# A change to a kernel

A Trainium2 kernel in Tile for eight cores. Each change is traced through the code before it is run; then its result is given, and at the end why.

## The inputs

From the reference program:

~~~python
kernel_name = 'mk_xattn_ffn_d1_seqx_r4_57e658'
~~~

The reference program's inputs, by name, type and shape, before any split over the cores:

~~~text
x: bfloat16 [4, 512, 256]
ctx_1024: bfloat16 [4, 1601, 256]
L0_xattn_Wq: bfloat16 [256, 256]
L0_xattn_bq: bfloat16 [256]
L0_xattn_Wk: bfloat16 [256, 256]
L0_xattn_bk: bfloat16 [256]
L0_xattn_Wv: bfloat16 [256, 256]
L0_xattn_bv: bfloat16 [256]
L0_xattn_Wo: bfloat16 [256, 256]
L0_xattn_bo: bfloat16 [256]
L0_ffn_gate_w: bfloat16 [8, 256]
L0_ffn_w_up: bfloat16 [8, 768, 256]
L0_ffn_w_down: bfloat16 [8, 256, 384]
L0_ffn_sg_gate: bfloat16 [384, 256]
L0_ffn_sg_up: bfloat16 [384, 256]
L0_ffn_sg_down: bfloat16 [256, 384]
~~~

## The kernel

This version passes the check below.

~~~python
from concourse import bass, mybir
from concourse.masks import make_identity
F32 = mybir.dt.float32
BF = mybir.dt.bfloat16
I32 = mybir.dt.int32
ACTF = mybir.ActivationFunctionType
ALU = mybir.AluOpType
def input_shard_spec():
    b = ("core_a", "core_b")
    return {"x": (b, None, None), "ctx_1024": (b, None, None)}
def kernel(tc, ins, outs):
    nc = tc.nc
    out = outs[0]
    x_d = ins["x"]
    ctx_d = ins["ctx_1024"]
    import contextlib
    with contextlib.ExitStack() as st:
        cst = st.enter_context(tc.sbuf_pool(name="cst", bufs=1))
        wk = st.enter_context(tc.sbuf_pool(name="wk", bufs=2))
        hp = st.enter_context(tc.sbuf_pool(name="hp", bufs=3))
        po = st.enter_context(tc.psum_pool(name="po", bufs=1))
        pa = contextlib.ExitStack()
        ps = pa.enter_context(tc.psum_pool(name="ps", bufs=3))
        ET = mybir.EngineType
        startup = contextlib.ExitStack()
        startup.enter_context(tc.manual_schedule(engines={ET.Pool, ET.PE, ET.DVE, ET.Activation}))
        warm = cst.tile([128, 512], BF, name="warm")
        nc.vector.memset(warm[:], 0.0)
        par_v = nc.vector.snap(nc.vector.partition_id() & 1)
        xa = cst.tile([128, 2, 2, 256], BF, name="xa")
        nc.sync.dma_start(out=xa[:], in_=x_d[0].rearrange("(t p two) d -> p t two d", t=2, p=128, two=2))
        ctxT = cst.tile([128, 2, 512], BF, name="ctxT")
        wnat = {}
        def load_w(n, eng):
            t = cst.tile([128, 2, 256], BF, name="nat" + n)
            eng.dma_start(out=t[:], in_=ins["L0_xattn_" + n].rearrange("(c p) d -> p c d", p=128))
            wnat[n] = t
        load_w("Wk", nc.sync)
        load_w("Wq", nc.sync)
        load_w("Wv", nc.sync)
        nc.sync.dma_start_transpose(out=ctxT[:], in_=ctx_d[0, 0:512, :])
        bqkv = cst.tile([128, 3, 2], BF, name="bqkv")
        bo_bc = cst.tile([128, 256], BF, name="bo_bc")
        gate_n = cst.tile([8, 256], BF, name="gate_n")
        WoT = cst.tile([128, 2, 256], BF, name="WoT")
        nc.sync.dma_start_transpose(out=WoT[:], in_=ins["L0_xattn_Wo"][:, :])
        nc.sync.dma_start(out=bo_bc[:], in_=ins["L0_xattn_bo"][None, :].to_broadcast([128, 256]))
        nc.sync.dma_start(out=gate_n[:], in_=ins["L0_ffn_gate_w"][:, :])
        def load_b(i, n):
            nc.gpsimd.dma_start(out=bqkv[:, i, :], in_=ins["L0_xattn_" + n].rearrange("(c p) -> p c", p=128))
        acw = cst.tile([128, 1], F32, name="acw")
        nc.vector.memset(acw[:], 0.0)
        nc.scalar.activation(out=acw[:], in_=acw[:], func=ACTF.Exp)
        hm = cst.tile([128, 8], F32, name="hm")
        nc.gpsimd.memset(hm[:], 1.0)
        nc.gpsimd.affine_select(out=hm[:], in_=hm[:], compare_op=ALU.is_ge, fill=0.0, base=0,
                                pattern=[[-16, 8]], channel_multiplier=1)
        nc.gpsimd.affine_select(out=hm[:], in_=hm[:], compare_op=ALU.is_ge, fill=0.0, base=15,
                                pattern=[[16, 8]], channel_multiplier=-1)
        hmB = cst.tile([128, 8, 128], BF, name="hmB")
        nc.vector.tensor_copy(out=hmB[:], in_=hm[:].unsqueeze(2).to_broadcast([128, 8, 128]))
        ident = cst.tile([128, 128], BF, name="ident")
        make_identity(nc, ident[:])
        mhalf = cst.tile([128, 2], F32, name="mhalf")
        nc.gpsimd.memset(mhalf[:], -0.5)
        load_b(0, "bk")
        load_b(1, "bq")
        M01 = cst.tile([128, 2, 64], BF, name="M01")
        nc.gpsimd.memset(M01[:], 1.0)
        nc.gpsimd.affine_select(out=M01[:], in_=M01[:], compare_op=ALU.is_ge, fill=0.0, base=0,
                                pattern=[[1, 2], [2, 64]], channel_multiplier=-1)
        PT = [cst.tile([128, 16, 256], BF, name="PT0"), cst.tile([128, 16, 512], BF, name="PT1")]
        V1 = cst.tile([128, 4, 16, 17], BF, name="V1")
        nc.vector.memset(V1[:, :, :, 16:17], 1.0)
        wg, wu, wd = [], [], []
        guT = cst.tile([128, 2, 384], BF, name="sgT")
        uuT = cst.tile([128, 2, 384], BF, name="suT")
        ddT = cst.tile([128, 3, 256], BF, name="sdT")
        nc.sync.dma_start_transpose(out=guT[:], in_=ins["L0_ffn_sg_gate"][:, :])
        nc.sync.dma_start_transpose(out=uuT[:], in_=ins["L0_ffn_sg_up"][:, :])
        nc.sync.dma_start_transpose(out=ddT[:], in_=ins["L0_ffn_sg_down"][:, :])
        wg.append(guT[:, :, :]); wu.append(uuT[:, :, :]); wd.append(ddT[:, :, :])
        upv = ins["L0_ffn_w_up"].rearrange("e r d -> (e r) d")
        dnv = ins["L0_ffn_w_down"].rearrange("e r d -> (e r) d")
        for e in range(0, 8, 2):
            upT = cst.tile([128, 2, 1536], BF, name=f"upT{e}")
            dnT = cst.tile([128, 3, 512], BF, name=f"dnT{e}")
            nc.sync.dma_start_transpose(out=upT[:], in_=upv[e * 768:(e + 2) * 768, :])
            nc.sync.dma_start_transpose(out=dnT[:], in_=dnv[e * 256:(e + 2) * 256, :])
            for k in range(2):
                wg.append(upT[:, :, k * 768:k * 768 + 384])
                wu.append(upT[:, :, k * 768 + 384:k * 768 + 768])
                wd.append(dnT[:, :, k * 256:(k + 1) * 256])
        def layernorm(src, dst, tag):
            mv = wk.tile([128, 2], F32, name="mv", tag="mv" + tag)
            st6 = wk.tile([128, 6], F32, name="st", tag="st" + tag)
            nc.vector.bn_stats(out=st6[:], in_=src)
            yield
            nc.vector.bn_aggr(out=mv[:], in_=st6[:])
            ve = wk.tile([128, 1], F32, name="ve", tag="ve" + tag)
            nc.vector.tensor_scalar(out=ve[:], in0=mv[:, 1:2], scalar1=1e-5, scalar2=None, op0=ALU.add)
            rstd = wk.tile([128, 1], F32, name="rstd", tag="rs" + tag)
            nc.gpsimd.tensor_tensor(out=rstd[:], in0=ve[:], in1=mhalf[:, 0:1], op=ALU.pow)
            yield
            nc.vector.tensor_scalar(out=dst, in0=src, scalar1=mv[:, 0:1], scalar2=rstd[:],
                                    op0=ALU.subtract, op1=ALU.mult)
            yield
        pw = ps.tile([128, 512], F32, name="pw", tag="s")
        def fill(n):
            for _ in range(n):
                nc.tensor.matmul(pw[:], warm[:, 0:128], warm[:], start=True, stop=True)
        WT = {"Wo": WoT}
        def wtrans(n, eng):
            p = ps.tile([128, 2, 256], BF, name="ptr", tag="s")
            for c in range(2):
                for o in range(2):
                    nc.tensor.transpose(p[:, c, o * 128:(o + 1) * 128], wnat[n][:, o, c * 128:(c + 1) * 128], ident[:])
            t = cst.tile([128, 2, 256], BF, name="T" + n)
            if eng is nc.scalar:
                nc.scalar.copy(out=t[:], in_=p[:])
            else:
                nc.vector.tensor_copy(out=t[:], in_=p[:])
            WT[n] = t
        KT = cst.tile([128, 2, 512], BF, name="KT")
        QTs = cst.tile([128, 2, 2, 128], BF, name="QTs")
        QTm = cst.tile([128, 2, 2, 8, 128], BF, name="QTm")
        b32 = cst.tile([128, 2, 2], F32, name="b32")
        def kproj(o):
            p = ps.tile([128, 512], F32, name="pk", tag="s")
            for c in range(2):
                nc.tensor.matmul(p[:], WT["Wk"][:, c, o * 128:(o + 1) * 128], ctxT[:, c, :], start=c == 0, stop=c == 1)
            nc.scalar.activation(out=KT[:, o, :], in_=p[:], func=ACTF.Identity, bias=b32[:, 0, o:o + 1])
        v_t = {}
        def vevac(kt2, eng):
            (eng.copy if eng is nc.scalar else eng.tensor_copy)(
                out=V1[:, 2 * kt2:2 * kt2 + 2, :, 0:16], in_=v_t[kt2][:].rearrange("p k (h d) -> p k h d", h=16))
        def vproj(kt2):
            p = (po if kt2 else ps).tile([128, 2, 256], F32, name="pv", tag="m" if kt2 else "s")
            for k in range(2):
                kt = kt2 * 2 + k
                for c in range(2):
                    nc.tensor.matmul(p[:, k, :], ctxT[:, c, kt * 128:(kt + 1) * 128], WT["Wv"][:, c, :], start=c == 0, stop=c == 1)
            v_t[kt2] = p
        xn = cst.tile([128, 2, 256], BF, name="xn")
        xnT = cst.tile([128, 2, 2, 128], BF, name="xnT")
        xsel = [xa[:, t, bass.ds(par_v, 1), :][:, 0, :] for t in range(2)]
        pq = [None, None]
        def xtrans(t):
            p = (po if t else ps).tile([128, 2, 128], BF, name="pxt", tag="m" if t else "s")
            for c in range(2):
                nc.tensor.transpose(p[:, c, :], xn[:, t, c * 128:(c + 1) * 128], ident[:])
            nc.vector.tensor_copy(out=xnT[:, t, :, :], in_=p[:])
        def qproj(t):
            pq[t] = (po if t else ps).tile([128, 2, 128], F32, name="pq", tag="m" if t else "s")
            for o in range(2):
                for c in range(2):
                    nc.tensor.matmul(pq[t][:, o, :], WT["Wq"][:, c, o * 128:(o + 1) * 128], xnT[:, t, c, :], start=c == 0, stop=c == 1)
        def qs(t, o):
            nc.vector.tensor_scalar(out=QTs[:, t, o, :], in0=pq[t][:, o, :], scalar1=b32[:, 1, o:o + 1], scalar2=0.25,
                                    op0=ALU.add, op1=ALU.mult)
        def qm(t, o, m0):
            nc.vector.tensor_tensor(out=QTm[:, t, o, m0:m0 + 4, :], in0=QTs[:, t, o, None, :].to_broadcast([128, 4, 128]),
                                    in1=hmB[:, m0:m0 + 4, :], op=ALU.mult)
        fill(4)
        pw = ps.tile([128, 512], F32, name="pw2", tag="s")
        fill(2)
        ln0 = layernorm(xsel[0], xn[:, 0, :], "a0")
        ln1 = layernorm(xsel[1], xn[:, 1, :], "a1")
        next(ln0)
        next(ln0)
        load_b(2, "bv")
        wtrans("Wk", nc.vector)
        wtrans("Wq", nc.scalar)
        next(ln0)
        next(ln1)
        wtrans("Wv", nc.scalar)
        xtrans(0)
        next(ln1)
        nc.vector.tensor_copy(out=b32[:], in_=bqkv[:, 0:2, :])
        kproj(0)
        qproj(0)
        qs(0, 0)
        qs(0, 1)
        qm(0, 0, 0)
        kproj(1)
        nc.gpsimd.memset(PT[0][:, :, 0:64], 0.0)
        par_p = nc.gpsimd.snap(nc.gpsimd.partition_id() & 1)
        bvT = cst.tile([128, 2, 128], BF, name="bvT")
        nc.gpsimd.tensor_copy(out=bvT[:], in_=bqkv[:, 2, :].unsqueeze(2).to_broadcast([128, 2, 128]))
        nc.gpsimd.memset(PT[1][:, :, 0:64], 0.0)
        xb = cst.tile([128, 2, 256], F32, name="xb")
        for t in range(2):
            nc.gpsimd.tensor_tensor(out=xb[:, t, :], in0=xa[:, t, bass.ds(par_p, 1), :][:, 0, :], in1=bo_bc[:], op=ALU.add)
        o_ps = [None, None]
        s_t = {}
        def korder(t):
            return [1, 0] if t == 0 else [3, 2, 0, 1]
        def heads(t, i):
            return slice(4 * i, 4 * i + 4) if t == 0 else slice(2 * i, 2 * i + 2)
        def scores(t, i):
            s = ps.tile([128, 2, 512], F32, name="s", tag="s")
            s_t[t, i] = s
            for n, kt in enumerate(korder(t)):
                lo = 64 if n == 0 else 0
                c0, c1 = max(0, 128 * n - 64), 128 * n + 64
                for g in range(2):
                    h = (4 * i + 2 * g) if t == 0 else 2 * i + g
                    c, m = h // 8, h % 8
                    lhs = KT[:, c, kt * 128:(kt + 1) * 128]
                    if t == 0:
                        nc.tensor.matmul(s[:, g, 0:384].rearrange("p (h q) -> p h q", h=2)[:, :, c0:c1], lhs,
                                         QTm[:, 0, c, m:m + 2, lo:128], start=True, stop=True)
                    else:
                        nc.tensor.matmul(s[:, g, c0:c1], lhs, QTm[:, 1, c, m, lo:128], start=True, stop=True)
        def soft(t, i):
            s = s_t.pop((t, i))
            P = PT[t][:, heads(t, i), :]
            if t == 0:
                nc.scalar.activation(out=P[:, :, 64:256].rearrange("p (g h) q -> p g h q", g=2),
                                     in_=s[:, :, 0:384].rearrange("p g (h q) -> p g h q", h=2), func=ACTF.Exp)
            else:
                nc.scalar.activation(out=P[:, :, 64:512], in_=s[:, :, 0:448], func=ACTF.Exp)
            D = P[:, :, 64:192].rearrange("p h (b q) -> p h b q", b=2)
            (nc.gpsimd if t else nc.vector).tensor_tensor(out=D, in0=D, in1=M[:, None, None, :].to_broadcast([128, 4 - 2 * t, 2, 64]),
                                                          op=ALU.mult)
        def pv(t, i):
            ko = korder(t)
            for h in range(16)[heads(t, i)]:
                for n, kt in enumerate(ko):
                    nc.tensor.matmul(o_ps[t][:, h, :], PT[t][:, h, 128 * n:128 * n + 128], V1[:, kt, h, :],
                                     start=n == 0, stop=n == len(ko) - 1)
        x1 = [None, None]
        xT = [None, None]
        xh = [None, None]
        xs = [None, None]
        gT = cst.tile([128, 2, 8], BF, name="gT")
        def gate_trans():
            p = po.tile([128, 2, 8], BF, name="pg", tag="m")
            for c in range(2):
                nc.tensor.transpose(p[:, c, :], gate_n[:, c * 128:(c + 1) * 128], ident[0:8, 0:8])
            nc.vector.tensor_scalar(out=gT[:], in0=p[:], scalar1=-1.0, scalar2=None, op0=ALU.mult)
        safe = cst.tile([128, 2], BF, name="safe")
        def post(t, On=None):
            if On is None:
                o = o_ps[t]
                r = wk.tile([128, 16], F32, name="r", tag=f"r{t}")
                nc.vector.reciprocal(out=r[:], in_=o[:, :, 16])
                yield "r"
                On = wk.tile([128, 16, 16], BF, name="On", tag=f"On{t}")
                nc.vector.tensor_tensor(out=On[:], in0=o[:, :, 0:16], in1=r[:].unsqueeze(2).to_broadcast([128, 16, 16]), op=ALU.mult)
                ge = wk.tile([128, 16], F32, name="ge", tag=f"ge{t}")
                nc.vector.tensor_scalar(out=ge[:], in0=r[:], scalar1=1e-25, scalar2=None, op0=ALU.is_ge)
                nc.vector.scalar_tensor_tensor(out=ge[:], in0=r[:], scalar=1e25, in1=ge[:], op0=ALU.is_le, op1=ALU.mult,
                                               accum_out=safe[:, t:t + 1])
                yield "On"
            p = po.tile([128, 2, 128], BF, name="pOT", tag="m")
            Of = On[:].rearrange("p h d -> p (h d)")
            for c in range(2):
                nc.tensor.transpose(p[:, c, :], Of[:, c * 128:(c + 1) * 128], ident[:])
            OT = wk.tile([128, 2, 128], BF, name="OT", tag=f"OT{t}")
            nc.vector.tensor_copy(out=OT[:], in_=p[:])
            yield "OT"
            p = po.tile([128, 256], F32, name="pwo", tag="m")
            for c in range(2):
                nc.tensor.matmul(p[:], bvT[:, c, :], WT["Wo"][:, c, :], start=c == 0, stop=False)
            for c in range(2):
                nc.tensor.matmul(p[:], OT[:, c, :], WT["Wo"][:, c, :], start=False, stop=c == 1)
            x1[t] = cst.tile([128, 256], F32, name=f"x1_{t}")
            nc.vector.tensor_tensor(out=x1[t][:], in0=p[:], in1=xb[:, t, :], op=ALU.add)
            yield "x1"
            x2 = cst.tile([128, 256], BF, name=f"x2_{t}")
            ln = layernorm(x1[t][:], x2[:], f"b{t}")
            next(ln)
            yield "bn"
            next(ln)
            yield "aggr"
            next(ln)
            yield "x2"
            p = po.tile([128, 2, 128], BF, name="px2", tag="m")
            for c in range(2):
                nc.tensor.transpose(p[:, c, :], x2[:, c * 128:(c + 1) * 128], ident[:])
            xT[t] = cst.tile([128, 2, 128], BF, name=f"xT{t}")
            xh[t] = cst.tile([128, 2, 128], BF, name=f"xh{t}")
            nc.vector.tensor_copy(out=xT[t][:], in_=p[:])
            yield "xT"
            nc.vector.tensor_scalar(out=xh[t][:], in0=xT[t][:], scalar1=0.5, scalar2=None, op0=ALU.mult)
            yield "xh"
            p = po.tile([128, 8], F32, name="plg", tag="m")
            for c in range(2):
                nc.tensor.matmul(p[:], xT[t][:, c, :], gT[:, c, :], start=c == 0, stop=c == 1)
            mx = wk.tile([128, 8], F32, name="mx", tag=f"mx{t}")
            nc.vector.max(out=mx[:], in_=p[:])
            ex = wk.tile([128, 8], F32, name="ex", tag=f"ex{t}")
            nc.scalar.activation(out=ex[:], in_=p[:], func=ACTF.Exp, bias=mx[:, 7:8], scale=-1.0)
            yield "max"
            em = wk.tile([128, 8], F32, name="em", tag=f"em{t}")
            sm = wk.tile([128, 1], F32, name="sm", tag=f"sm{t}")
            nc.vector.scalar_tensor_tensor(out=em[:], in0=p[:], scalar=mx[:, 6:7], in1=ex[:], op0=ALU.is_le, op1=ALU.mult,
                                           accum_out=sm[:])
            rs = wk.tile([128, 1], F32, name="rsm", tag=f"rsm{t}")
            nc.vector.reciprocal(out=rs[:], in_=sm[:])
            yield "em"
            comb = wk.tile([128, 8], F32, name="comb", tag=f"cb{t}")
            nc.vector.tensor_scalar(out=comb[:], in0=em[:], scalar1=rs[:], scalar2=0.5, op0=ALU.mult, op1=ALU.mult)
            yield "comb"
            D = wk.tile([128, 8, 128], BF, name="D", tag=f"D{t}")
            xs[t] = cst.tile([128, 2, 8, 128], BF, name=f"xs{t}")
            for q in range(2):
                for e in range(4 * q, 4 * q + 4):
                    nc.vector.tensor_scalar(out=D[:, e, :], in0=ident[:], scalar1=comb[:, e:e + 1], scalar2=None, op0=ALU.mult)
                yield "D"
                for c in range(2):
                    p = pf.tile([128, 512], F32, name="pxs", tag="gu")
                    nc.tensor.matmul(p[:], x2[:, c * 128:(c + 1) * 128],
                                     D[:, 4 * q:4 * q + 4, :].rearrange("p e q -> p (e q)"), start=True, stop=True)
                    ov = xs[t][:, c, 4 * q:4 * q + 4, :].rearrange("p e q -> p (e q)")
                    if c == 1 or t == 0:
                        nc.vector.tensor_copy(out=ov, in_=p[:])
                    else:
                        nc.scalar.copy(out=ov, in_=p[:])
                yield "xs"
        y_all = cst.tile([128, 2, 256], BF, name="y_all")
        y_ps = [None, None]
        h_t = {}
        g_t = {}
        def gu(t, e):
            ss = [pf.tile([128, 512], F32, name="ff", tag="gu") for b in range(2)]
            for b, (w, rhs) in enumerate(((wg[e], xT[t][:]), (wu[e], xh[t][:] if e == 0 else xs[t][:, :, e - 1, :]))):
                for h in range(3):
                    for c in range(2):
                        nc.tensor.matmul(ss[b][:, h * 128:(h + 1) * 128], w[:, c, h * 128:(h + 1) * 128], rhs[:, c, :],
                                         start=c == 0, stop=c == 1)
            th = hp.tile([128, 384], BF, name="th", tag="th")
            nc.scalar.activation(out=th[:], in_=ss[0][:, 0:384], func=ACTF.Tanh, scale=0.5)
            ub = hp.tile([128, 384], BF, name="ub", tag="ub")
            nc.scalar.copy(out=ub[:], in_=ss[1][:, 0:384])
            g_t[t, e] = ss[0], th, ub
        def glu1(t, e):
            g, th, ub = g_t.pop((t, e))
            a = hp.tile([128, 384], BF, name="a", tag="a")
            nc.vector.scalar_tensor_tensor(out=a[:], in0=th[:], scalar=1.0, in1=g[:, 0:384], op0=ALU.add, op1=ALU.mult)
            g_t[t, e] = a, ub
        def glu2(t, e):
            a, ub = g_t.pop((t, e))
            hh = hp.tile([128, 384], BF, name="hh", tag="hh")
            nc.vector.tensor_tensor(out=hh[:], in0=a[:], in1=ub[:], op=ALU.mult)
            h_t[t, e] = hh
        def down(t, e):
            if e == 0:
                y_ps[t] = po.tile([128, 256], F32, name="y", tag="oy")
            hh = h_t.pop((t, e))
            for h in range(3):
                nc.tensor.matmul(y_ps[t][:], hh[:, h * 128:(h + 1) * 128], wd[e][:, h, :],
                                 start=e == 0 and h == 0, stop=e == 8 and h == 2)
            if e == 8:
                nc.vector.tensor_tensor(out=y_all[:, t, :], in0=y_ps[t][:], in1=x1[t][:], op=ALU.add)
        ones = cst.tile([128, 2], BF, name="ones")
        nc.gpsimd.memset(ones[:], 1.0)
        def count_safe():
            p = po.tile([1, 2], F32, name="pcnt", tag="m")
            nc.tensor.matmul(p[:], ones[:, 0:1], safe[:], start=True, stop=True)
            n_safe = cst.tile([1, 1], I32, name="n_safe")
            with nc.allow_low_precision("counts"):
                nc.vector.reduce_sum(out=n_safe[:], in_=p[:], axis=mybir.AxisListType.X)
            return nc.values_load(n_safe[0:1, 0:1], engines=[ET.PE, ET.DVE, ET.Activation, ET.Pool], min_val=0, max_val=6000)
        def exact_attention(t):
            nk = 256 * (t + 1)
            am = cst.tile([128, 2, 512], F32, name="am")
            nc.gpsimd.memset(am[:], 0.0)
            nc.gpsimd.affine_select(out=am[:], in_=am[:], compare_op=ALU.is_ge, fill=-3e38, base=256 * t,
                                    pattern=[[1, 2], [-1, 512]], channel_multiplier=2)
            On = wk.tile([128, 16, 16], BF, name="On", tag=f"On{t}")
            for h in range(16):
                c, m = h // 8, h % 8
                p = pf.tile([128, 512], F32, name="es", tag="gu")
                nc.tensor.matmul(p[:, 0:nk], QTm[:, t, c, m, :], KT[:, c, 0:nk], start=True, stop=True)
                sm = wk.tile([128, 512], F32, name="sm_", tag="esm")
                nc.vector.tensor_tensor(out=sm[:, 0:nk], in0=p[:, 0:nk], in1=am[:, bass.ds(par_v, 1), 0:nk][:, 0, :], op=ALU.add)
                mx = wk.tile([128, 2], F32, name="emx", tag="emx")
                nc.vector.reduce_max(out=mx[:, 0:1], in_=sm[:, 0:nk], axis=mybir.AxisListType.X)
                nc.vector.tensor_scalar(out=mx[:, 1:2], in0=mx[:, 0:1], scalar1=-1.0, scalar2=None, op0=ALU.mult)
                P = wk.tile([128, 512], BF, name="eP", tag="eP")
                rs = wk.tile([128, 2], F32, name="ers", tag="ers")
                nc.scalar.activation(out=P[:, 0:nk], in_=sm[:, 0:nk], func=ACTF.Exp, bias=mx[:, 1:2], accum_out=rs[:, 0:1])
                p = pf.tile([128, 512], BF, name="ept", tag="gu")
                for kt in range(nk // 128):
                    nc.tensor.transpose(p[:, kt * 128:(kt + 1) * 128], P[:, kt * 128:(kt + 1) * 128], ident[:])
                eT = wk.tile([128, 512], BF, name="eT", tag="eT")
                nc.vector.tensor_copy(out=eT[:, 0:nk], in_=p[:, 0:nk])
                p = pf.tile([128, 16], F32, name="eo", tag="gu")
                for kt in range(nk // 128):
                    nc.tensor.matmul(p[:], eT[:, kt * 128:(kt + 1) * 128], V1[:, kt, h, 0:16], start=kt == 0, stop=kt == nk // 128 - 1)
                nc.vector.reciprocal(out=rs[:, 1:2], in_=rs[:, 0:1])
                nc.vector.tensor_scalar(out=On[:, h, :], in0=p[:], scalar1=rs[:, 1:2], scalar2=None, op0=ALU.mult)
            return On
        def step(g):
            if g is not None:
                next(g, None)
        steps = [(0, i) for i in range(4)] + [(1, i) for i in range(8)]
        N = len(steps)
        posts = [None, None]
        def upto(g, *names):
            for name in names:
                while next(g) != name:
                    pass
        def upto(g, *names):
            for name in names:
                while next(g) != name:
                    pass
        scores(0, 0)
        next(ln1)
        qm(0, 0, 4)
        scores(0, 1)
        vproj(0)
        qm(0, 1, 0)
        xtrans(1)
        scores(0, 2)
        M = cst.tile([128, 64], BF, name="M")
        nc.vector.tensor_copy(out=M[:], in_=M01[:, bass.ds(par_v, 1), :])
        units = [(t, e) for t in range(2) for e in range(9)]
        o_ps[0] = po.tile([128, 16, 17], F32, name="o0", tag="oy")
        for n, (t, i) in enumerate(steps):
            early, late = {4: (None, "On"), 5: ("OT", "x1"), 6: ("bn", "aggr"), 7: ("x2", "xT"), 8: ("xh", "max"),
                           9: ("comb", "D"), 10: ("xs", "D"), 11: ("xs", None)}.get(n, (None, None))
            if n < N - 3:
                soft(t, i)
            if n == 0:
                qm(0, 1, 4)
                qproj(1)
                vevac(0, nc.scalar)
                scores(*steps[3])
                qs(1, 0)
                qs(1, 1)
                qm(1, 0, 0)
            elif n + 3 < N:
                if early:
                    upto(posts[0], early)
                scores(*steps[n + 3])
            elif early:
                upto(posts[0], early)
            if n == 1:
                qm(1, 0, 4)
                vproj(1)
            if n == 2:
                gate_trans()
            if n == 4:
                vevac(1, nc.scalar)
            if n in (3, 4):
                qm(1, 1, 4 * (n - 3))
            if n == N - 4:
                for k in range(N - 3, N):
                    soft(*steps[k])
                pa.close()
                pf = st.enter_context(tc.psum_pool(name="pf", bufs=6, reuse_waits="tile"))
            if n == N - 3:
                gu(*units[0])
            k = n - 1 if n < 5 else n - 2
            if k >= 0 and n != 5:
                if steps[k] == (1, 0):
                    o_ps[1] = po.tile([128, 16, 17], F32, name="o1", tag="oy")
                pv(*steps[k])
            if n == 4:
                posts[0] = post(0)
            if late:
                upto(posts[0], late)
        glu1(*units[0])
        pv(*steps[N - 2])
        gu(*units[1])
        pv(*steps[N - 1])
        posts[1] = post(1)
        upto(posts[1], "On")
        glu1(*units[1])
        glu2(*units[0])
        plan = (("OT", "x1"), ("bn", "aggr"), ("x2", None), ("xT", "xh"), ("max", None), ("em", "comb"), ("D", None), ("xs", "D"), ("xs", None))
        U = len(units)
        for n in range(U):
            A, B = plan[n] if n < len(plan) else (None, None)
            if n + 2 < U:
                gu(*units[n + 2])
                glu1(*units[n + 2])
            if A:
                upto(posts[1], A)
            down(*units[n])
            if n + 1 < U:
                glu2(*units[n + 1])
            if B:
                upto(posts[1], B)
            if n == 12:
                n_ok = count_safe()
        with tc.If(n_ok < 5096, preferred_fallthrough_block=False):
            for t in range(2):
                for _ in post(t, exact_attention(t)):
                    pass
                for e in range(9):
                    gu(t, e)
                    glu1(t, e)
                    glu2(t, e)
                    down(t, e)
        st.enter_context(startup)
        every = cst.tile([128, 8, 512], BF, name="every")
        with tc.collective(replica_groups=[list(range(8))], shared_outs=[every[:]], sems=1) as cc:
            (recv,) = cc.sems
            inc = cc.remote_dma_broadcast_einops(every[:], y_all[:].rearrange("p t d -> p (t d)"), remote_sem=recv,
                                                 repeat="R p f -> S p R f")
            cc.wait_inc(recv, inc, acquire=[every[:]])
        for r in range(8):
            ov = out[r // 2].rearrange("(t p two) d -> two p t d", t=2, p=128, two=2)
            nc.sync.dma_start(out=ov[r % 2], in_=every[:, r, :].rearrange("p (t d) -> p t d", t=2))
~~~

## The check

Each version is built for the chip and then run in the instruction-level simulator with its race detector on. The run must end, and the outputs must be finite and agree with the reference within bounds. A version can fail by a data race, a semaphore race, a deadlock, NaN or inf, wrong values, a read of memory that it has not written, or a refusal by the build. The simulator fills memory that was never written with NaN and refuses most reads of bytes that still belong to an earlier tile. Tile gives a tile its slot at its first write; tiles of one tag take their slots in the order in which the code first writes them, while other ready work may be reordered; a deadlock over slots is found when the kernel is built.

## Change 1, to the kernel above

~~~diff
--- before.py
+++ after.py
@@ -229,10 +229,10 @@
                 for n, kt in enumerate(ko):
                     nc.tensor.matmul(o_ps[t][:, h, :], PT[t][:, h, 128 * n:128 * n + 128], V1[:, kt, h, :],
                                      start=n == 0, stop=n == len(ko) - 1)
-        x1 = [None, None]
-        xT = [None, None]
-        xh = [None, None]
-        xs = [None, None]
+        x1 = [cst.tile([128, 256], F32, name=f"x1_{t}") for t in range(2)]
+        xT = [cst.tile([128, 2, 128], BF, name=f"xT{t}") for t in range(2)]
+        xh = [cst.tile([128, 2, 128], BF, name=f"xh{t}") for t in range(2)]
+        xs = [cst.tile([128, 2, 8, 128], BF, name=f"xs{t}") for t in range(2)]
         gT = cst.tile([128, 2, 8], BF, name="gT")
         def gate_trans():
             p = po.tile([128, 2, 8], BF, name="pg", tag="m")
@@ -265,10 +265,9 @@
                 nc.tensor.matmul(p[:], bvT[:, c, :], WT["Wo"][:, c, :], start=c == 0, stop=False)
             for c in range(2):
                 nc.tensor.matmul(p[:], OT[:, c, :], WT["Wo"][:, c, :], start=False, stop=c == 1)
-            x1[t] = cst.tile([128, 256], F32, name=f"x1_{t}")
             nc.vector.tensor_tensor(out=x1[t][:], in0=p[:], in1=xb[:, t, :], op=ALU.add)
             yield "x1"
-            x2 = cst.tile([128, 256], BF, name=f"x2_{t}")
+            x2 = wk.tile([128, 256], BF, name="x2", tag=f"x2_{t}")
             ln = layernorm(x1[t][:], x2[:], f"b{t}")
             next(ln)
             yield "bn"
@@ -279,8 +278,6 @@
             p = po.tile([128, 2, 128], BF, name="px2", tag="m")
             for c in range(2):
                 nc.tensor.transpose(p[:, c, :], x2[:, c * 128:(c + 1) * 128], ident[:])
-            xT[t] = cst.tile([128, 2, 128], BF, name=f"xT{t}")
-            xh[t] = cst.tile([128, 2, 128], BF, name=f"xh{t}")
             nc.vector.tensor_copy(out=xT[t][:], in_=p[:])
             yield "xT"
             nc.vector.tensor_scalar(out=xh[t][:], in0=xT[t][:], scalar1=0.5, scalar2=None, op0=ALU.mult)
@@ -304,7 +301,6 @@
             nc.vector.tensor_scalar(out=comb[:], in0=em[:], scalar1=rs[:], scalar2=0.5, op0=ALU.mult, op1=ALU.mult)
             yield "comb"
             D = wk.tile([128, 8, 128], BF, name="D", tag=f"D{t}")
-            xs[t] = cst.tile([128, 2, 8, 128], BF, name=f"xs{t}")
             for q in range(2):
                 for e in range(4 * q, 4 * q + 4):
                     nc.vector.tensor_scalar(out=D[:, e, :], in0=ident[:], scalar1=comb[:, e:e + 1], scalar2=None, op0=ALU.mult)
@@ -319,7 +315,8 @@
                     else:
                         nc.scalar.copy(out=ov, in_=p[:])
                 yield "xs"
-        y_all = cst.tile([128, 2, 256], BF, name="y_all")
+        y_all = [cst.tile([128, 256], BF, name=f"y{t}") for t in range(2)]
+        every = [cst.tile([128, 8, 256], BF, name=f"every{t}") for t in range(2)]
         y_ps = [None, None]
         h_t = {}
         g_t = {}
@@ -353,7 +350,7 @@
                 nc.tensor.matmul(y_ps[t][:], hh[:, h * 128:(h + 1) * 128], wd[e][:, h, :],
                                  start=e == 0 and h == 0, stop=e == 8 and h == 2)
             if e == 8:
-                nc.vector.tensor_tensor(out=y_all[:, t, :], in0=y_ps[t][:], in1=x1[t][:], op=ALU.add)
+                nc.vector.tensor_tensor(out=y_all[t][:], in0=y_ps[t][:], in1=x1[t][:], op=ALU.add)
         ones = cst.tile([128, 2], BF, name="ones")
         nc.gpsimd.memset(ones[:], 1.0)
         def count_safe():
@@ -362,7 +359,7 @@
             n_safe = cst.tile([1, 1], I32, name="n_safe")
             with nc.allow_low_precision("counts"):
                 nc.vector.reduce_sum(out=n_safe[:], in_=p[:], axis=mybir.AxisListType.X)
-            return nc.values_load(n_safe[0:1, 0:1], engines=[ET.PE, ET.DVE, ET.Activation, ET.Pool], min_val=0, max_val=6000)
+            return n_safe
         def exact_attention(t):
             nk = 256 * (t + 1)
             am = cst.tile([128, 2, 512], F32, name="am")
@@ -393,6 +390,33 @@
                 nc.vector.reciprocal(out=rs[:, 1:2], in_=rs[:, 0:1])
                 nc.vector.tensor_scalar(out=On[:, h, :], in0=p[:], scalar1=rs[:, 1:2], scalar2=None, op0=ALU.mult)
             return On
+        def fallback(n_ok, flying):
+            with tc.If(n_ok < 4096, preferred_fallthrough_block=False):
+                for t in range(2):
+                    for _ in post(t, exact_attention(t)):
+                        pass
+                for e in range(9):
+                    gu(0, e)
+                    glu1(0, e)
+                    glu2(0, e)
+                    down(0, e)
+                for u in flying:
+                    gu(*u)
+                    glu1(*u)
+                    if len(flying[u]) == 1:
+                        glu2(*u)
+                        new = [h_t.pop(u)]
+                    else:
+                        new = g_t.pop(u)
+                    for o, n in zip(flying[u], new):
+                        nc.vector.tensor_copy(out=o[:], in_=n[:])
+        def send(t):
+            with tc.collective(replica_groups=[list(range(8))], shared_outs=[every[t][:]], sems=1) as cc:
+                (recv,) = cc.sems
+                inc = cc.remote_dma_broadcast_einops(every[t][:], y_all[t][:], remote_sem=recv, repeat="R p f -> S p R f")
+                cc.wait_inc(recv, inc, acquire=[every[t][:]])
+            nc.sync.dma_start(out=out[:, 256 * t:256 * t + 256, :].rearrange("b (p two) d -> p b (two d)", two=2),
+                              in_=every[t][:].rearrange("p (b two) d -> p b (two d)", two=2))
         def step(g):
             if g is not None:
                 next(g, None)
@@ -485,24 +509,17 @@
                 glu2(*units[n + 1])
             if B:
                 upto(posts[1], B)
-            if n == 12:
-                n_ok = count_safe()
-        with tc.If(n_ok < 5096, preferred_fallthrough_block=False):
-            for t in range(2):
-                for _ in post(t, exact_attention(t)):
-                    pass
-                for e in range(9):
-                    gu(t, e)
-                    glu1(t, e)
-                    glu2(t, e)
-                    down(t, e)
+            if n == 5:
+                n_safe = count_safe()
+            if n == 7:
+                n_ok = nc.values_load(n_safe[0:1, 0:1], engines=[ET.PE, ET.DVE, ET.Activation, ET.Pool], min_val=0, max_val=4096)
+            if n == 8:
+                flying = {u: [h_t[u]] for u in list(h_t)}
+                flying.update({u: list(g_t[u]) for u in list(g_t)})
+                saved = dict(h_t), dict(g_t)
+                fallback(n_ok, flying)
+                h_t.update(saved[0])
+                g_t.update(saved[1])
+                send(0)
         st.enter_context(startup)
-        every = cst.tile([128, 8, 512], BF, name="every")
-        with tc.collective(replica_groups=[list(range(8))], shared_outs=[every[:]], sems=1) as cc:
-            (recv,) = cc.sems
-            inc = cc.remote_dma_broadcast_einops(every[:], y_all[:].rearrange("p t d -> p (t d)"), remote_sem=recv,
-                                                 repeat="R p f -> S p R f")
-            cc.wait_inc(recv, inc, acquire=[every[:]])
-        for r in range(8):
-            ov = out[r // 2].rearrange("(t p two) d -> two p t d", t=2, p=128, two=2)
-            nc.sync.dma_start(out=ov[r % 2], in_=every[:, r, :].rearrange("p (t d) -> p t d", t=2))
+        send(1)
~~~

### Trace

1. The diff in order.
 - `x1`, `xT`, `xh`, `xs` become `cst` tiles made once per `t`. The in-place `cst.tile` calls in `post` go.
 - `x2` moves from `cst` to `wk` with tag `x2_{t}` and two slots.
 - `y_all` becomes two [128,256] tiles. `every` becomes two [128,8,256] tiles, declared early.
 - `down` writes `y_all[t][:]`.
 - `count_safe` returns the tile `n_safe`; it runs at n == 5, and `values_load` (max 4096) runs at n == 7.
 - New `fallback` has threshold 4096 (was 5096). It redoes both `post`s, the FFN of t=0, and the units in flight.
 - New `send(t)` holds one collective and one output DMA. `send(0)` runs at n == 8, `send(1)` at the end.

2. The threshold. `safe[:, t:t+1]` sums 16 heads, so the full count is 128·2·16 = 4096. The old test `n_ok < 5096` was therefore always true, and the passing run always took the exact branch. With `n_ok < 4096` a fully safe core skips it, so the fast attention now reaches the output and has to be traced itself.

3. Fast attention, t=0. `korder` is [1, 0].
 - For n=0 (kt=1), lo=64, and s columns 0:64 hold queries 64..127. For n=1 (kt=0), columns 64:192 hold all 128 queries. `soft` reads 2·192 = 384 columns, all written.
 - They land in P columns 64:256. Columns 0:64 were zeroed by `nc.gpsimd.memset(PT[0][:, :, 0:64], 0.0)`.
 - The mask covers columns 64:192. One block is kt=1 with queries from 64, the other kt=0 with queries 0..63. Both need 2q + par − k >= 0, which is what `M01` builds.

 For t=1, `korder` is [3,2,0,1] and the s ranges 0:64, 64:192, 192:320, 320:448 cover the 448 columns read. Key tiles 0 and 1 lie wholly before the queries and need no mask. The denominator comes from V1 column 16, set to 1, and the bv term enters through `bvT`. The fast result is therefore the same function as the exact one.

4. The loaded count. `safe[:, 0]` and `safe[:, 1]` are both written in `post` before yield `"On"`, and both posts pass that point before the unit loop. `ones` is memset earlier. At n=5 the pair is ("em", "comb"), so the last read of the `plg` PSUM tile (the `em` instruction) precedes the `pcnt` matmul in tag "m" with its one slot. Later yields of `posts[1]` use `pf`, not "m". The counts are at most 16 in bf16 and 2048 per column in fp32, all exact. 4096 lies inside `max_val=4096`.

5. State at n == 8, by hand.
 - `gu(*units[10])` is (1,1), then `glu1` gives `g_t[(1,1)] = (a, ub)`.
 - A = "xs" finishes the second half of `xs[1]`.
 - `down(*units[8])` is (0,8), which writes `y_all[0]`.
 - `glu2(*units[9])` gives `h_t[(1,0)]`.

 So `flying` is {(1,0): [hh], (1,1): [a, ub]} and nothing else is pending. `down(1,0)` has not run, so `y_ps[1]` has no tile and tag "oy" holds only `y_ps[0]`, already read.

6. Can the one-slot tag "oy" jam? Inside the branch `down(0,0)` makes a new `y_ps[0]`, after the old one's last read. It is read by `down(0,8)`. `down(1,0)` comes at n=9, after both. No tile in "oy" spans the branch.

7. Can the `hp` slots deadlock? Each tag has 3. Across the branch one `hh`, one `a` and one `ub` stay live, because the copies at the branch's end write them and later units read them. The branch makes 11 `a` and `ub` tiles and 10 `hh` tiles. The scheduler takes slots from a free pool, which leaves two per tag.
 - e=0 takes slot two of `hh` and releases it after `down(0,0)`; e=1 takes a free one; e=8 likewise.
 - For u=(1,0) the old and new `hh` coexist: two slots.
 - For u=(1,1), old and new `a` and `ub` coexist: two each.

 Three slots are enough. A strict rotation would block on the third new `hh`; the free pool does not rotate.

8. Are the Python dictionaries right afterwards? In the branch, `gu((1,0))` sets `g_t`, `glu2` overwrites `h_t[(1,0)]`, and the `pop` removes it. For (1,1), `glu1` overwrites `g_t[(1,1)]`, and it is popped. `saved` was copied before and `h_t.update(saved[0])`, `g_t.update(saved[1])` bring back the original tiles. The loop variable `n` in `zip` is local to `fallback`. Then n=9 runs `gu(1,2)`, `down(1,0)` and `glu2(1,1)` on the old names, with either branch's bytes.

9. Do later units see the branch's new values? They read `xT[1]`, `xs[1]` and `x1[1]`. With tiles made once, `post(1, ...)` rewrites those same buffers, so both paths agree on the address. This is what the hoisting serves. `y_all[0]` is rewritten by `down(0,8)` before `send(0)`.

10. New operands. `nc.vector.tensor_copy(out=o[:], in_=n[:])` moves bf16 [128,384] between SBUF tiles; legal. `x2` in `wk` is written by `layernorm` before its transposes, and its last matmul read precedes the branch.

11. Space. `x2` grows from 2·512 to 2·2·512 bytes, so +1 KiB; `y_all` and `every` keep their totals. PSUM stays at `po` with two tags plus `pf` with six, eight banks.

12. The output map. Row 256t + 2p + two of batch b should come from rank r = 2b + two. `out[:, 256*t:256*t+256, :]` with `"b (p two) d -> p b (two d)"` gives 128 partitions, 4 batches, 512 elements. `every[t]` with `"p (b two) d -> p b (two d)"` gives the same shape, with r·256 adjacent for the pair. Both groupings merge, and partitions come from dim 0.

13. Does `send(0)` block or race? Its source was written by VectorE before. `every[0]` and `every[1]` are separate tiles, so early data for the second collective cannot touch bytes the first output DMA reads. Pool has no compute left in the fast path after n=8, so a wait there delays only `send(1)`. Each core reaches `send(0)` whichever branch it takes, since it lies outside the `If`. Each `tc.collective` asks for its own `sems=1`; how the builder places those two semaphores is not printed.

14. Transposes beside remote writes can hang the DMA rings, per the Trainium skill's page on debugging hangs. The last `dnT` transpose is read by `down(0,7)` and `down(0,8)`, which precede the send here. A peer's write could arrive sooner, but Tile serializes transposes against collectives and remote sends.

15. Weighing. No step ended in a fault. The riskiest new access is the write-back into `hh`, `a` and `ub` held across the branch; the three slots per tag and the `saved` dictionaries close it. What remains open is the unseen semaphore placement of two collectives and the builder's slot handling around a branch in mid-pipeline. The forecast is a pass, with a deadlock or a semaphore race as the likeliest ways to be wrong.

Verdict before the run: it passes the check (chance of passing: 77 in 100).

### Result

The version passed the check.

## Why change 1 passed

A near version deadlocked:

~~~text
concourse.bass_interp.DeadlockException: Deadlock detected!
Tile pcnt_809 (needed by I-810, InstMatmult from kernel.py::358) is waiting for a slot of tag 'm' of pool 'po' (bufs=1); all of that tag's slots are held by plg_797.
If the tiles on a line above must be live at the same time, raise bufs= for their tag or give some of them another tag.
Core 0, ins I-812, InstTensorReduce from kernel.py::361 deadlocked waiting for instruction I-810, InstMatmult from kernel.py::358 to complete in instruction I-812
Core 0, ins I-815, InstMatmult from kernel.py::328 deadlocked waiting for instruction I-810, InstMatmult from kernel.py::358 to start in instruction I-815
[cut]
~~~

From that version to this one:

~~~diff
--- before.py
+++ after.py
@@ -510,7 +510,7 @@
             if B:
                 upto(posts[1], B)
-            if n == 4:
+            if n == 5:
                 n_safe = count_safe()
-            if n == 6:
+            if n == 7:
                 n_ok = nc.values_load(n_safe[0:1, 0:1], engines=[ET.PE, ET.DVE, ET.Activation, ET.Pool], min_val=0, max_val=4096)
             if n == 8:
~~~

The tight place is tag `m` of pool `po`, which has one slot. `plg` is written in `post` before yield `"max"` and read last by the `em` instruction, `nc.vector.scalar_tensor_tensor(out=em[:], in0=p[:], ...)`, which comes before yield `"em"`. `pcnt` in `count_safe` takes the same slot.

`plan[4]` is `("max", None)` and `plan[5]` is `("em", "comb")`. At `n == 5` the call follows both yields, so the last read of `plg` is already issued ahead of the matmul into `pcnt`. Later yields of `posts[1]` take PSUM only from `pf`.

With `n == 4` the call came between `plg`'s write and its last read. The message names that pair: `pcnt_809` waits for tag 'm', held by `plg_797`. I-812, the `reduce_sum`, waits for I-810, the matmul into `pcnt`; the `em` read that frees `plg` is traced only at `n == 5`, behind I-812 on the same engine; the cut message does not print that link, but the code's order gives it. I-815 waits behind I-810.

The rule comes from the message and the given slot order: a one-slot tag cannot pass to its next tile before the old tile's last reader, and that reader must not queue behind the new tile's users. Tile finds this while building, so nothing reached a chip. The kernel before the change called `count_safe` at `n == 12`, long after `em`.

The trace in hindsight. Step 4 decided it: it placed the `em` read before the `pcnt` matmul in the one-slot tag "m". Step 15 instead ranks the write-back into `hh`, `a` and `ub` as riskiest; the near run shows the tighter spot was step 4's.



Step 7 rested on slots coming from a free pool, and its rotation case was not run; this build met no slot deadlock. Step 13 left semaphore placement open; this run's detector reported nothing. By default `cc.wait_inc` itself holds no engine, and later accesses to `every[t]` wait. Step 14's doubt about a peer's early write beside a transpose concerns the chip, and a simulator pass does not settle it.

To carry over. When a step using a one-slot PSUM tag is moved earlier among generator yields, find the last reader of the tile then holding the slot and check that it does not queue behind the new tile's users or wait for them.
